# A change to a kernel

A Trainium2 kernel in raw Bass. Each change is traced through the code before it is run; then its result is given, and at the end why.

## The inputs

The reference program's inputs, by name, type and shape:

~~~text
x: float32 [4, 512, 512]
ctx_1024: float32 [4, 512, 256]
L0_attn_wq: float32 [512, 512]
L0_attn_wk: float32 [512, 512]
L0_attn_wv: float32 [512, 512]
L0_attn_wo: float32 [512, 512]
L0_attn_fq1_w: float32 [32, 32]
L0_attn_fq1_b: float32 [32]
L0_attn_fq2_w: float32 [32, 32]
L0_attn_fq2_b: float32 [32]
L0_attn_fk1_w: float32 [32, 32]
L0_attn_fk1_b: float32 [32]
L0_attn_fk2_w: float32 [32, 32]
L0_attn_fk2_b: float32 [32]
L0_attn_norm_w: float32 [32]
L0_xattn_in_proj_w: float32 [512, 256]
L0_xattn_conv_w: float32 [512, 1, 4]
L0_xattn_conv_b: float32 [512]
L0_xattn_x_proj_w: float32 [48, 512]
L0_xattn_dt_proj_w: float32 [512, 16]
L0_xattn_dt_proj_b: float32 [512]
L0_xattn_A_log: float32 [512, 16]
L0_xattn_D: float32 [512]
L0_ffn_gate_w: float32 [2048, 512]
L0_ffn_gate_b: float32 [2048]
L0_ffn_val_w: float32 [2048, 512]
L0_ffn_val_b: float32 [2048]
L0_ffn_out_w: float32 [512, 2048]
L0_ffn_out_b: float32 [512]
~~~

## The kernel

This version passes the check below. Parts that the changes do not touch are left out, as marked.

~~~python
from contextlib import ExitStack
import concourse.bass as bass
from concourse import mybir
fp32 = mybir.dt.float32
bf16 = mybir.dt.bfloat16
fp8 = mybir.dt.float8e4
ALU = mybir.AluOpType
ACT = mybir.ActivationFunctionType
AX = mybir.AxisListType
P = 128
BATCH, L, D = 4, 512, 512
CTX = 256
HEADS, DK = 16, 32
GROUPS = HEADS * DK // P
HPG = P // DK
TT = L // P
KT = D // P
N = 16
RANK = 16
TAPS = 4
# ... lines 21 to 24 left out
WPC = WCH // 3
SCALE = DK ** -0.5
# ... lines 27 to 30 left out
UNITS = 2 * N
TOTAL = BATCH * UNITS
W_IN, W_MISC, W_ATTN = 16 * 9, 16 * 9, 16 * 4
SETUP_V = 15
class Signal:
    def __init__(self, ctx, nc, name, per_row):
        self.sem = ctx.enter_context(nc.semaphore(name))
        self.per_row = per_row
    def at(self, b, n=None):
        return self.sem, b * self.per_row + (self.per_row if n is None else n)
class Banks:
    def __init__(self, ctx, nc, name, count, products):
        self.banks = [ctx.enter_context(nc.psum_tensor(f"{name}{k}", [P, 512], fp32)) for k in range(count)]
        self.full_sem = [ctx.enter_context(nc.semaphore(f"{name}{k}_full")) for k in range(count)]
        self.drained_sem = [ctx.enter_context(nc.semaphore(f"{name}{k}_drained")) for k in range(count)]
        self.place, self.order = {}, [key for key, _ in products]
        used, last = [0] * count, [-1] * count
        for i, (key, allowed) in enumerate(products):
            k = min(allowed, key=lambda k: last[k])
            assert key not in self.place
            self.place[key] = (k, used[k])
            used[k] += 1
            last[k] = i
        self.emitted = 0
    def begin(self, *key):
        assert self.order[self.emitted] == key, (self.order[self.emitted], key)
        self.emitted += 1
    def bank(self, *key):
        return self.banks[self.place[key][0]]
    def full(self, *key):
        return self.full_sem[self.place[key][0]]
    def drained(self, *key):
        return self.drained_sem[self.place[key][0]]
    def free_at(self, *key):
        k, r = self.place[key]
        return self.drained_sem[k], r
    def full_at(self, *key):
        k, r = self.place[key]
        return self.full_sem[k], r + 1
    def drained_at(self, *key):
        k, r = self.place[key]
        return self.drained_sem[k], r + 1
    def all_full_at(self, *keys):
        last = {}
        for key in keys:
            k, r = self.place[key]
            last[k] = max(last.get(k, -1), r)
        return [(self.full_sem[k], r + 1) for k, r in last.items()]
    def all_drained_at(self, *keys):
        last = {}
        for key in keys:
            k, r = self.place[key]
            last[k] = max(last.get(k, -1), r)
        return [(self.drained_sem[k], r + 1) for k, r in last.items()]
def quarters(half):
    return (2 * half, 2 * half + 1)
def front_products(b):
    return [(b, "xin", e) for e in range(KT)] + [(b, "xdbl")]
def attention_products(b):
    out = []
    for g in range(GROUPS):
        out += [(b, m, g) for m in ("q1", "q2", "k1", "k2")]
        if g + 1 < GROUPS:
            out += [(b, "q", g + 1)]
        if g:
            out += [(b, "ms", g - 1)]
        if b + 1 < BATCH and g == 2:
            out += [(b + 1, "dt", 0), (b + 1, "dt", 1)]
        out += [(b, "kfT", g), (b, "S", g, 0), (b, "S", g, 1), (b, "kv", g)]
        if g + 1 < GROUPS:
            out += [(b, "k", g + 1)]
        out += [(b, "o", g), (b, "S", g, 2), (b, "S", g, 3)]
        if g + 1 < GROUPS:
            out += [(b, "v", g + 1)]
        if b == 0 and g == 1:
            out += [(0, "gsum")]
    return out
def ffn_products(f, b):
    out = [(f, "rT")] + [(f, "xqT", k) for k in range(KT)]
    for t in range(TT):
# ... lines 111 to 115 left out
                out += [(f, "hT", t - 1, j) for j in quarters(c - 1)]
        if t:
# ... lines 118 to 136 stand in the diff
        out += on(every, [(f, "yT", t) for t in range(TT)])
        out += on(every, ffn_products(f, b if b < BATCH else None))
        if b < BATCH:
            out += on(every, [(b, "q", 0), (b, "k", 0)])
        out += on(every, [(f, "hT", TT - 1, j) for j in quarters(0)])
        if b + 1 < BATCH:
# ... lines 143 to 149 stand in the diff
    return out
FIRST_POINTS = [("r", i) for i in range(4)] + [("a", g, i) for g in range(GROUPS) for i in range(7)]
LATER_POINTS = ([("r", i) for i in range(8)]
                + [("f", t, i) for t in range(TT) for i in range(2 if t else 3)]
                + [("a", g, i) for g in range(GROUPS) for i in (0, 2, 4, 6)][:-1])
assert len(FIRST_POINTS) == len(LATER_POINTS) == UNITS
# ... lines 156 to 161 stand in the diff
def decoder_layer(nc, x, ctxT, wqT, wkT, wvT, woT, fmaps, fbias, normw, inT, convw, convb, xpT, dtpT, dtb, alog,
                  dskip, wffn, ffbias, outb, ident, ident16, id96, causal, headones, out, parts):
    ctx = ExitStack()
    with ctx:
        def sb(name, shape, dt=fp32):
            return ctx.enter_context(nc.sbuf_tensor(name, shape, dt))
        def signal(name, per_row):
            return Signal(ctx, nc, name, per_row)
        def once(name):
            return ctx.enter_context(nc.semaphore(name))
        WQ, WK, WV, WO = (sb(n, [P, KT, D]) for n in ("WQ", "WK", "WV", "WO"))
# ... lines 173 to 175 left out
        NW = sb("NW", [P, 1])
        WIN = sb("WIN", [P, CTX // P, D])
# ... lines 178 to 189 stand in the diff
        ZROW = sb("ZROW", [32, P], bf16)
        OUTB = sb("OUTB", [P, D])
        IDF = sb("IDF", [P, P])
# ... lines 193 to 203 left out
        ONEC = sb("ONEC", [P, 1])
        XBC = sb("XBC", [2 * N + RANK, L])
# ... lines 206 to 216 stand in the diff
        OT = sb("OT", [P, KT, L])
        ARENA = sb("ARENA", [P, 6144])
        CT = X1[:, 0:CTX // P, :]
        DECAY, decay_before, turn = [], [], 0
        for u in range(TOTAL):
            point = (LATER_POINTS if u >= UNITS else FIRST_POINTS)[u % UNITS]
# ... lines 223 to 237 left out
        KFN = part(3072, 512).rearrange("p (c d) -> p c d", c=TT)
        V = [part(3584 + 512 * i, 512).rearrange("p (c d) -> p c d", c=TT) for i in range(2)]
# ... lines 240 to 245 left out
        Z = part(0, 2048).rearrange("p (t d) -> p t d", t=TT)
        KVB = part(5632, 384).rearrange("p (c d) -> p c d", c=3)
        XQT = part(1024, 1024, bf16).rearrange("p (k t) -> p k t", k=KT)
        G = [part(2048 + 512 * i, 512) for i in range(2)]
        HT = part(3072, 1024, bf16).rearrange("p (k t) -> p k t", k=HK)
# ... lines 251 to 265 left out
        RSTD = sb("RSTD", [P, TT])
# ... lines 267 to 277 left out
        ABS = sb("ABS", [P, WCH])
        ASUM = sb("ASUM", [P, 3])
# ... lines 280 to 287 stand in the diff
        w_attn = once("w_attn")
        bias_parts = once("bias_parts")
# ... lines 290 to 306 left out
        u_ready = signal("u_ready", KT)
# ... lines 308 to 312 left out
        ln_ready = signal("ln_ready", KT)
        sp_step = signal("sp_step", 3 * KT)
# ... lines 315 to 331 stand in the diff
        nmr_step = signal("nmr_step", 1)
        xn_ready = signal("xn_ready", TT)
        kv_step = signal("kv_step", GROUPS)
        kv_ready = signal("kv_ready", GROUPS)
# ... lines 336 to 342 stand in the diff
        rp_step = signal("rp_step", 5)
        h_step = signal("h_step", 6 * TT)
        hr_ready = signal("hr_ready", 2 * TT)
        bias_added = signal("bias_added", 1)
        block = ctx.enter_context(nc.Block())
        @block.sync
        def _(sp):
            def context(b):
                sp.dma_start(CT, ctxT[b].rearrange("(k p) t -> p k t", p=P)).then_inc(ctx_loaded.sem, 16)
            def c_row(u):
# ... lines 353 to 361 stand in the diff
            def load_abs(i):
                if i >= len(ABS_STAGE):
                    sp.wait_ge(abs_done, i - len(ABS_STAGE) + 1)
                sp.dma_start(ABS_STAGE[i % len(ABS_STAGE)], wffn[i]).then_inc(w_abs[i % len(ABS_STAGE)], 16)
            def load_tern(j):
                before = [m for m in range(j) if tern_buffer(m) == tern_buffer(j)]
                if before:
                    sp.wait_ge(tern_done, before[-1] + 1)
                else:
                    sp.wait_ge(abs_done, WCH)
                sp.dma_start(TERN_STAGE[tern_buffer(j)], wffn[j]).then_inc(w_tern[tern_buffer(j)], 16)
            def residual_rows(b):
                if b + 1 < BATCH:
                    sp.wait_ge(*sp_step.at(b + 1, 6))
                else:
                    sp.wait_ge(*R.drained_at(b - 1, "yT", TT - 1))
                sp.dma_start(X1[:, :, :], x[b].rearrange("(t p) d -> p t d", p=P)).then_inc(x_loaded.sem, 16)
            def result_rows(f, t):
                sp.wait_ge(*R.drained_at(f, "O", t))
                sp.dma_start(out[f, t * P:(t + 1) * P, :], X2[:, t, :]).then_inc(out_stored.sem, 16)
            context(0)
# ... lines 383 to 389 stand in the diff
            for dst, src in ((IDF[:, :], ident), (IDB[:, :], ident16), (CAUSAL[:, :], causal),
                             (HONES[:, :], headones), (FM[:, :, :], fmaps),
                             (FB[:, :], fbias), (NW[:, :], normw), (OUTB[:, :], outb.partition_broadcast(P)),
                             (BIAS[:, :], ffbias)):
                sp.dma_start(dst, src).then_inc(w_misc, 16)
            for dst, src in ((WQ, wqT), (WK, wkT), (WV, wvT), (WO, woT)):
                sp.dma_start(dst[:, :, :], src.rearrange("(k p) n -> p k n", p=P)).then_inc(w_attn, 16)
            for i in range(len(ABS_STAGE)):
                load_abs(i)
# ... lines 399 to 408 stand in the diff
            sp.wait_ge(parts_stored, 16 * 3)
            for g in range(2):
# ... lines 411 to 419 stand in the diff
                if j == 15:
                    for m in range(4):
# ... lines 422 to 426 left out
            for b in range(1, BATCH):
                f = b - 1
                sp.wait_ge(*R.full_at(f, "o", GROUPS - 1))
                sp.dma_start(XB, x[b].rearrange("(t p) d -> p t d", p=P)).then_inc(xb_loaded.sem, 16)
                for j in range(UNITS):
                    if j == 10:
                        if b + 1 < BATCH:
                            sp.wait_ge(*R.drained_at(f, "yT", TT - 1))
                            context(b + 1)
                        else:
                            residual_rows(b)
                    if j in (13, 15, 18, 20):
# ... lines 439 to 446 stand in the diff
                result_rows(BATCH - 1, t)
            sp.wait_ge(*out_stored.at(BATCH - 1))
        @block.tensor
        def _(pe):
            def product(key, terms, ready=()):
                R.begin(*key)
                for r in (R.free_at(*key), *ready):
                    pe.wait_ge(*r)
                for n, (o, lhs, rhs, start) in enumerate(terms):
                    last = pe.matmul(o, lhs, rhs, start=start, stop=n == len(terms) - 1)
                last.then_inc(R.full(*key), 1)
            def over_k(o, pairs):
                return [(o, lhs, rhs, n == 0) for n, (lhs, rhs) in enumerate(pairs)]
            def xin(b, e):
                key = (b, "xin", e)
                product(key, over_k(R.bank(*key)[:, :], [(WIN[:, k, e * P:(e + 1) * P], CT[:, k, :])
                                                         for k in range(CTX // P)]),
                        [ctx_loaded.at(b)])
            def xdbl(b):
                key = (b, "xdbl")
                product(key, over_k(R.bank(*key)[0:2 * N + RANK, :], [(WXP[:, k, :], U[:, k, :]) for k in range(KT)]),
# ... lines 468 to 474 stand in the diff
                R.begin(*key)
                for r in (R.free_at(*key), *ready):
                    pe.wait_ge(*r)
                for i in range(KT):
                    last = pe.transpose(o[:, i * P:(i + 1) * P], source(i), IDF[:, :])
                last.then_inc(R.full(*key), 1)
            def normed_T(b, k):
                transposes((b, "xnT", k), lambda t: XB[:, t, k * P:(k + 1) * P], [xn_ready.at(b)])
            def qk(b, name, g):
                w, key = {"q": WQ, "k": WK}[name], (b, name, g)
                product(key, over_k(R.bank(*key)[:, :],
                                    [(w[:, k, g * P:(g + 1) * P], XNT[:, k, :]) for k in range(KT)]),
                        R.all_drained_at(*((b, "xnT", k) for k in range(KT))))
            def v(b, g):
# ... lines 489 to 492 left out
                for t in range(TT):
                    for k in range(KT):
                        last = pe.matmul(o[:, t * P:(t + 1) * P], XNT[:, k, t * P:(t + 1) * P],
                                         WV[:, k, g * P:(g + 1) * P], start=k == 0, stop=k == KT - 1)
                last.then_inc(R.full(*key), 1)
            def feature(b, i, g):
                key = (b, ("q1", "q2", "k1", "k2")[i], g)
                src, of = ((QT, "q"), (KTT, "k"))[i // 2]
                product(key, over_k(R.bank(*key)[:, :], [(FM[:, i, :], src)]), [R.drained_at(b, of, g)])
            def keys_T(b, g):
                transposes((b, "kfT", g), lambda c: KF[:, c * P:(c + 1) * P], [R.drained_at(b, "k2", g)])
            def kv(b, g):
# ... lines 505 to 509 left out
                for c in range(TT - 1):
                    last = pe.matmul(o[:, c * P:(c + 1) * P], KFN[:, c, :], V[(g + 1) % 2][:, c, :], start=True, stop=True)
                last.then_inc(R.full(*key), 1)
            def scores(b, g, h):
# ... lines 514 to 519 left out
                for c in range(TT):
                    last = pe.matmul(o[:, c * P:(c + 1) * P], KF[rows, c * P:(c + 1) * P],
                                     QF[rows, c * P:(c + 1) * P], start=True, stop=True)
                last.then_inc(R.full(*key), 1)
            def attend(b, g, pair):
# ... lines 525 to 536 left out
                for c in range(TT):
                    for h in heads:
                        rows = slice(DK * h, DK * (h + 1))
                        last = pe.matmul(o[rows, c * P:(c + 1) * P], V[(g + 1) % 2][:, c, rows],
                                         ST[h % 2][:, c * P:(c + 1) * P], start=False, stop=True,
                                         skip_group_check=True)
                if pair:
                    last.then_inc(R.full(*key), 1)
            def mean_square(b, g):
                key = (b, "ms", g)
                product(key, over_k(R.bank(*key)[:, :], [(HONES[:, :], OT[:, g, :])]), [sq_ready.at(b, g + 1)])
            def project(b, t):
                key = (b, "wo", t)
                product(key, over_k(R.bank(*key)[:, :],
                                    [(OT[:, k, t * P:(t + 1) * P], WO[:, k, :]) for k in range(KT)]),
                        [R.drained_at(b, "o", GROUPS - 1)])
            def mixer_T(b, t):
                transposes((b, "yT", t), lambda e: Z[:, e, t * P:(t + 1) * P], [yg_ready.at(b)])
            def spread_b(u):
                b, _, n = unit(u)
                if u >= 2:
                    pe.wait_ge(*dbu_done.at(0, u - 1))
                if u % UNITS == 0:
# ... lines 560 to 587 stand in the diff
                R.begin(*key)
                pe.wait_ge(*R.free_at(*key))
                pe.wait_ge(*rp_step.at(f))
                for t in range(TT):
                    last = pe.transpose(o[:, t * P:(t + 1) * P], RP[:, t, :, :].rearrange("p g r -> p (g r)"),
                                        IDB[:, :])
                last.then_inc(R.full(*key), 1)
            def rows_T(f, k):
                transposes((f, "xqT", k), lambda t: OT[:, t, k * P:(k + 1) * P], [xr_ready.at(f)])
            def up(f, t, c):
# ... lines 598 to 601 left out
                for i, m in enumerate(("G", "V")):
# ... lines 603 to 608 left out
                    for k in range(KT):
                        w = W8[:, WPC * i + 2 * k + c // 2, (c % 2) * 512:(c % 2) * 512 + 512]
                        last = pe.matmul(o, XQT[:, k, t * P:(t + 1) * P], w, start=False, stop=k == KT - 1)
                    last.then_inc(R.full(*key), 1)
# ... lines 613 to 615 left out
            def down(f, t):
# ... lines 617 to 621 left out
                pe.matmul(o[:, 0:2], ZROW[:, :], ZROW[:, 0:2], start=True, stop=False,
                          skip_group_check=True)
                for k in range(HK):
                    last = pe.matmul(o, HT[:, k, :], W8[:, 2 * WPC + k // 2, (k % 2) * 512:(k % 2) * 512 + 512],
                                     start=False, stop=k == HK - 1, skip_group_check=True)
                last.then_inc(R.full(*key), 1)
# ... lines 628 to 686 left out
            def step(b, f):
                new = b is not None
                front = new and b + 1 < BATCH
                mean_square(f, GROUPS - 1)
# ... lines 691 to 696 left out
                if new:
                    units(b, "r", 1)
                    units(b, "r", 2)
                    for k in range(KT):
# ... lines 701 to 708 stand in the diff
                units(b, "r", 6)
                scales_T(f)
# ... lines 711 to 745 left out
        def _(act):
            def drain(key, dst, src):
                act.wait_ge(*R.full_at(*key))
                act.activation(dst, src, ACT.Copy).then_inc(R.drained(*key), 1)
            def tap(b, e):
# ... lines 751 to 753 left out
                act.activation(U[:, e, :], R.bank(b, "xin", e)[:, :], ACT.Identity, bias=CB[:, e:e + 1],
                               scale=CW[:, e, TAPS - 1:TAPS]).then_inc(tap_done.sem, 1)
            def silu_u(b, e):
                act.wait_ge(*R.drained_at(b, "xin", e))
                act.activation(U[:, e, :], U[:, e, :], ACT.Silu).then_inc(u_ready.sem, 1)
            def rstd(b, i):
# ... lines 760 to 762 left out
                act.activation(RSTD[:, :], LNV[:, :], ACT.Exp, scale=-0.5).then_inc(ln_rstd[i].sem, 1)
            def step_size(b, e):
# ... lines 765 to 768 left out
                act.activation(ex, R.bank(*key)[:, :], ACT.Abs, bias=DTB[:, e:e + 1]).then_inc(dt_raw.sem, 1)
                act.activation(DT[:, e, :], R.bank(*key)[:, :], ACT.Relu, bias=DTB[:, e:e + 1])\
                   .then_inc(R.drained(*key), 1)
                act.wait_ge(*dt_raw.at(b, e + 1))
                act.activation(ex, ex, ACT.Exp, scale=-1.0).then_inc(ex_ready.sem, 1)
            def logs(b, e):
                if b:
                    act.wait_ge(*dbu_done.at(b - 1, N * (e // 2 + 1)))
                act.wait_ge(*ex_ready.at(b, e + 1))
                act.activation(DU[:, e, :], EXS[e], ACT.Square, bias=SHIFTC[:, :], scale=THIRD_ROOT)\
                   .then_inc(series_ready.sem, 1)
                act.activation(LOGS[e], EXS[e], ACT.Ln, bias=ONEC[:, :]).then_inc(ln_ready.sem, 1)
            def decay(u):
                b, h, n = unit(u)
# ... lines 783 to 785 left out
                elif decay_before[u] is not None:
                    act.wait_ge(*scan_done.at(0, decay_before[u] + 1))
                to = decay_of(u)
                for i in range(2):
# ... lines 790 to 805 stand in the diff
                    return
# ... lines 807 to 816 stand in the diff
                    for m in tern_at(j - 1):
                        ternary(m)
            def values(b, g):
                drain((b, "v", g), V[(g + 1) % 2].rearrange("p c d -> p (c d)"), R.bank(b, "v", g)[:, :])
            def first_factor(b, g, i):
                name, dst = (("q1", T1), ("k1", T2))[i]
                act.wait_ge(*R.full_at(b, name, g))
                act.activation(dst, R.bank(b, name, g)[:, :], ACT.Identity, bias=FB[:, 2:3] if i else FBS[:, :],
                               scale=1.0 if i else SCALE).then_inc(R.drained(b, name, g), 1)
# ... lines 826 to 828 left out
            def rms(b, g):
                key = (b, "ms", g)
                act.wait_ge(*R.full_at(*key))
                act.activation(OT[:, g, :], R.bank(*key)[:, :], ACT.Ln, bias=EPSC[:, :], scale=1.0 / DK)\
                   .then_inc(R.drained(*key), 1)
                act.wait_ge(*R.drained_at(*key))
                act.activation(OT[:, g, :], OT[:, g, :], ACT.Exp, scale=-0.5).then_inc(rms_ready.sem, 1)
            def gate_z(b, t):
                act.wait_ge(*nmr_step.at(b, 1))
                act.activation(Z[:, t, :], X1[:, t, :], ACT.Silu, bias=NMR[:, t:t + 1],
                               scale=RSTD[:, t:t + 1]).then_inc(sz_ready.sem, 1)
# ... lines 840 to 889 left out
            def x_proj(b):
                drain((b, "xdbl"), XBC[:, :], R.bank(b, "xdbl")[0:2 * N + RANK, :])
            def attention(b, f):
# ... lines 893 to 922 left out
                square(b, GROUPS - 1)
            def first_row():
# ... lines 925 to 936 left out
                    step_size(0, e)
                    logs(0, e - 1)
# ... lines 939 to 946 stand in the diff
                units(0, "r", 1)
                values(0, 0)
                units(0, "r", 2)
                for e in range(KT):
                    tap(1, e)
                units(0, "r", 3)
# ... lines 953 to 958 stand in the diff
                new = b is not None
                front = new and b + 1 < BATCH
                rms(f, GROUPS - 1)
                if new:
# ... lines 963 to 965 left out
                    units(b, "r", 1)
                    rstd(b, 0)
# ... lines 968 to 975 stand in the diff
                exp_and_log()
                if new:
                    normed_columns(b)
                units(b, "r", 3)
                units(b, "r", 4)
                units(b, "r", 5)
# ... lines 982 to 988 stand in the diff
                units(b, "r", 7)
                rows_T(f)
                if new:
                    for i in (10, 11, 12):
                        decay(b * UNITS + i)
                    act.preload_act_table_set("silu_and_others")
                for t in range(TT):
# ... lines 996 to 1004 left out
                    if new:
                        round_hidden(f, t)
                        if t == 1:
                            exp_and_log()
                            for i in (13, 14, 15, 16):
                                decay(b * UNITS + i)
# ... lines 1011 to 1016 stand in the diff
                    decay(b * UNITS + 17)
                    decay(b * UNITS + 18)
# ... lines 1019 to 1029 left out
            act.activation(ACOL[:, :, :], ACOL[:, :, :], ACT.Exp).then_inc(setup_a, 1)
            act.wait_ge(setup_v, 5)
            first_row()
            for b in range(1, BATCH):
                step(b, b - 1)
            step(None, BATCH - 1)
        @block.gpsimd
        def _(pool):
            def bias(f):
                pool.wait_ge(*xn2_ready.at(f))
                pool.tensor_tensor(X2[:, :, :], X2[:, :, :], OUTB[:, :].unsqueeze(1).broadcast_to([P, TT, D]),
# ... lines 1041 to 1054 stand in the diff
                    bias(u // UNITS - 1)
            bias(BATCH - 1)
        @block.vector
        def _(dve):
            def setup():
                done = 0
                def step(ins, hold=True):
                    nonlocal done
                    done += 1
                    ins.then_inc(setup_v, 1)
                    if hold:
                        dve.wait_ge(setup_v, done)
                step(dve.memset(EPSC[:, :], EPS), False)
                step(dve.memset(ONEC[:, :], 1.0), False)
                step(dve.memset(MAGICC[:, :], MAGIC), False)
                step(dve.memset(MAGICN[:, :], -MAGIC), False)
                step(dve.memset(SHIFTC[:, :], -0.75 * THIRD_ROOT), False)
                step(dve.memset(ONES, 1.0), False)
                for i in range(len(DEC)):
                    step(dve.memset(DEC[i][:, :, 0:1], 0.0), False)
                step(dve.memset(RP[:, :, :, :], 0.0), False)
                dve.wait_ge(setup_a, 1)
                step(dve.tensor_scalar(ACOL[:, :, :], ACOL[:, :, :], -1.0, None, ALU.mult), False)
                return step
            def split_biases():
                def step(ins):
                    nonlocal done
                    done += 1
                    ins.then_inc(bias_parts, 1)
# ... lines 1084 to 1090 stand in the diff
                step(dve.tensor_tensor(BREST[:, :], BREST[:, :], BPART[:, 1, :], ALU.subtract))
                step(dve.tensor_copy(BPART[:, 2, :], BREST[:, :]))
            def more_setup(step):
                dve.wait_ge(w_misc, W_MISC)
                step(dve.tensor_scalar(FBS[:, :], FB[:, 0:1], SCALE, None, ALU.mult), False)
                dve.wait_ge(w_attn, W_ATTN)
                step(dve.tensor_scalar(WO[:, :, :], WO[:, :, :], NW[:, 0:1], None, ALU.mult), False)
                step(dve.memset(ZROW[:, :], 0.0), False)
# ... lines 1099 to 1107 left out
            def normed(b, i, src, ready):
                dve.wait_ge(*ln_rstd[i].at(b))
                dst = src if i == 0 else OT
                for t in range(TT):
                    dve.tensor_scalar(dst[:, t, :], src[:, t, :], MV[:, t, 0:1], RSTD[:, t:t + 1],
                                      ALU.subtract, ALU.mult).then_inc(ready.sem, 1)
            def conv(b, e):
                dve.wait_ge(*tap_done.at(b, e + 1))
                x_in = R.bank(b, "xin", e)
                for s in range(1, TAPS):
                    if s > 1:
                        dve.wait_ge(*conv_step.at(b, e * (TAPS - 2) + s - 1))
                    ins = dve.scalar_tensor_tensor(U[:, e, s:], x_in[:, 0:L - s], CW[:, e, TAPS - 1 - s:TAPS - s],
                                                   U[:, e, s:], ALU.mult, ALU.add)
                    ins.then_inc(conv_step.sem if s < TAPS - 1 else R.drained(b, "xin", e), 1)
            def split(b):
                bc = BC3[b % 2]
                dve.wait_ge(*R.drained_at(b, "xdbl"))
                dve.tensor_copy(bc[0:32, :], XBC[0:32, :]).then_inc(split_step.sem, 1)
                dve.wait_ge(*split_step.at(b, 1))
                dve.tensor_tensor(BCR, XBC[0:32, :], bc[0:32, :], ALU.subtract).then_inc(split_step.sem, 1)
# ... lines 1129 to 1135 left out
            def softplus(b, e):
                ex, s, lg = EXS[e], DU[:, e, :], LOGS[e]
                dve.wait_ge(*series_ready.at(b, e + 1))
                dve.scalar_tensor_tensor(s, s, 1.0 - 0.75 ** 2 / 3, ex, ALU.add, ALU.mult).then_inc(sp_step.sem, 1)
                dve.wait_ge(*ln_ready.at(b, e + 1))
                dve.scalar_tensor_tensor(lg, ex, SMALL, lg, ALU.is_lt, ALU.add).then_inc(sp_step.sem, 1)
# ... lines 1142 to 1145 left out
                dve.tensor_tensor(DT[:, e, :], DT[:, e, :], s, ALU.add).then_inc(dt_ready.sem, 1)
                dve.wait_ge(*dt_ready.at(b, e + 1))
                dve.tensor_tensor(s, DT[:, e, :], U[:, e, :], ALU.mult).then_inc(du_ready.sem, 1)
            def inputs_b(u):
# ... lines 1150 to 1157 stand in the diff
            def scan(u):
                dve.wait_ge(*dbu_done.at(0, u + 1))
                dve.wait_ge(*da_ready.at(0, u + 1))
                w = flat(W[u % 4])
                dve.tensor_tensor_scan(w, flat(decay_of(u)), w, 0.0, ALU.mult, ALU.add).then_inc(scan_done.sem, 1)
            def units(b, *point):
# ... lines 1164 to 1167 left out
                if u + 1 < TOTAL:
# ... lines 1169 to 1182 left out
            def states(b, g):
# ... lines 1184 to 1188 left out
                dve.tensor_tensor(KVB[:, 1, :], KVB[:, 1, :], KVB[:, 0, :], ALU.add).then_inc(kv_step.sem, 1)
                dve.wait_ge(*kv_step.at(b, g + 1))
                dve.tensor_tensor(KVB[:, 2, :], KVB[:, 2, :], KVB[:, 1, :], ALU.add).then_inc(kv_ready.sem, 1)
# ... lines 1192 to 1201 left out
            def row_scales(f):
# ... lines 1203 to 1210 left out
                dve.tensor_scalar(SXQ[:, :], RIN[:, :], 127.0, None, ALU.mult).then_inc(q_step.sem, 1)
# ... lines 1212 to 1258 left out
            def round_hidden(f, t):
                dve.wait_ge(*h_step.at(f, 6 * (t + 1)))
                for half in range(2):
                    h = hidden_half(t, half)
                    dve.tensor_scalar(h, h, HAM[:, 3, t:t + 1], MAGIC, ALU.mult, ALU.add).then_inc(hr_ready.sem, 1)
            def result(f, t):
# ... lines 1265 to 1267 left out
                dve.scalar_tensor_tensor(X2[:, t, :], R.bank(f, "O", t)[:, :], SHO[:, t:t + 1], X2[:, t, :],
                                         ALU.mult, ALU.add).then_inc(R.drained(f, "O", t), 1)
# ... lines 1270 to 1273 left out
            def ternary_scales():
# ... lines 1275 to 1279 left out
                dve.tensor_scalar(GA127[:, :], GAM[:, :], 1.0 / 127, None, ALU.mult).then_inc(gam_step, 1)
                dve.wait_ge(gam_step, 3)
            def ternary(j):
# ... lines 1283 to 1285 left out
                dve.tensor_scalar(src, src, GAI[:, w:w + 1], MAGIC, ALU.mult, ALU.add).then_inc(tern_step, 1)
                dve.wait_ge(tern_step, 2 * j + 1)
                dve.tensor_scalar(src, src, MAGIC - 1.0, MAGIC + 1.0, ALU.max, ALU.min).then_inc(tern_step, 1)
            def residual(f, t):
# ... lines 1290 to 1292 left out
                dve.tensor_tensor(X1[:, t, :], R.bank(f, "wo", t)[:, :], X1[:, t, :], ALU.add)\
                   .then_inc(R.drained(f, "wo", t), 1)
            def gate_shift(f):
                dve.wait_ge(*ln_rstd[1].at(f))
                dve.scalar_tensor_tensor(NMR[:, :], MV[:, :, 0], -1.0, RSTD[:, :], ALU.mult, ALU.mult)\
# ... lines 1298 to 1305 stand in the diff
                    dve.wait_ge(*out_stored.at(f - 1))
                dve.tensor_tensor(X2[:, t, :], R.bank(f, "yT", t)[:, :], X1[:, t, :], ALU.add)\
# ... lines 1308 to 1313 left out
            def attention(b):
                for g in range(GROUPS):
# ... lines 1316 to 1356 left out
            def step(b, f):
# ... lines 1358 to 1433 left out
def kernel(**inputs):
# ... lines 1435 to 1439 left out
    at = {k[8:]: v for k, v in a.items() if k.startswith("L0_attn_")}
# ... lines 1441 to 1452 left out
    rows = dict(
# ... lines 1454 to 1459 left out
        dtb=columns(mx["dt_proj_b"]), alog=columns(mx["A_log"]), dskip=columns(mx["D"]),
# ... lines 1461 to 1477 left out
~~~

## The check

Each version is built for the chip and then run in the instruction-level simulator with its race detector on. The run must end, and the outputs must be finite and agree with the reference within bounds. A version can fail by a data race, a semaphore race, a deadlock, NaN or inf, wrong values, a read of memory that it has not written, or a refusal by the build. The simulator fills memory that was never written with NaN and refuses most reads of bytes that still belong to an earlier tile. The race detector takes semaphore waits and drains, with what follows from them, as order. Queue order serves between TensorE's matmuls and transposes, except in the row-tile case below; on another engine it does not order a compute instruction's write after an earlier compute instruction's read, whatever the distance. It also counts as data races, when nothing orders them, two engines on one PSUM bank and 32-partition quadrant, reads included; two matmuls from different row tiles of one tiling mode into one bank and quadrant; and two Pool instructions in which different Q7 cores both read or both write the same 16 partitions, the cores being counted from each operand's start partition. A wait on an engine's compute instruction covers its earlier compute instructions. Most reads of SBUF or PSUM bytes last written under another tensor's name are refused, padding included.

## Change 1, to the kernel above

~~~diff
--- before.py
+++ after.py
@@ -118,19 +118,19 @@
             out += [(f, "O", t - 1)]
     return out
 def all_products():
-    every, three, last = (0, 1, 2, 3), (0, 1, 2), (3,)
+    every, five, last = (0, 1, 2, 3, 4, 5), (0, 1, 2, 3, 4), (5,)
     def on(banks, keys):
         return [(key, banks) for key in keys]
     def attention(b):
-        return [(key, last if key[1] == "o" else three) for key in attention_products(b)]
+        return [(key, last if key[1] == "o" else five) for key in attention_products(b)]
     out = on(every, front_products(0) + [(0, "dt", e) for e in range(KT)] + [(0, "xnT", k) for k in range(KT)])
-    out += on(three, [(0, "q", 0), (0, "k", 0), (0, "v", 0)] + front_products(1))
+    out += on(five, [(0, "q", 0), (0, "k", 0), (0, "v", 0)] + front_products(1))
     out += attention(0)
     for b in range(1, BATCH + 1):
         f = b - 1
-        out += on(three, [(f, "ms", GROUPS - 1)])
+        out += on(five, [(f, "ms", GROUPS - 1)])
         if b < BATCH:
-            out += on(three, [(b, "dt", 2), (b, "dt", 3)])
+            out += on(five, [(b, "dt", 2), (b, "dt", 3)])
         out += on(every, [(f, "wo", t) for t in range(TT)])
         if b < BATCH:
             out += on(every, [(b, "xnT", k) for k in range(KT)])
@@ -143,7 +143,7 @@
             out += on(every, [(b + 1, "xdbl")])
         out += on(every, [(f, "hT", TT - 1, j) for j in quarters(1)])
         if b < BATCH:
-            out += on(three, [(b, "v", 0)])
+            out += on(five, [(b, "v", 0)])
         out += on(every, [(f, "O", TT - 1)])
         if b < BATCH:
             out += attention(b)
@@ -156,6 +156,8 @@
 UNIT_AT = [{p: b * UNITS + j for j, p in enumerate(LATER_POINTS if b else FIRST_POINTS)} for b in range(BATCH)]
 def unit_at(b, point):
     return None if b is None else UNIT_AT[b].get(point)
+def accumulator(u):
+    return u // N % 3
 def unit(u):
     b, j = divmod(u, UNITS)
     return b, j // N, j % N
@@ -178,12 +180,12 @@
         CW = sb("CW", [P, KT, TAPS])
         CB = sb("CB", [P, KT])
         WXP = sb("WXP", [P, KT, 2 * N + RANK])
-        WDT = sb("WDT", [2 * N + RANK, D])
         DTB = sb("DTB", [P, KT])
         ACOL = sb("ACOL", [P, KT, N])
         DSK = sb("DSK", [P, KT])
         W8 = sb("W8", [P, WCH, 1024], fp8)
         BROW = sb("BROW", [P, HID], bf16)
+        WDT = BROW[32:32 + RANK, 0:2 * D].bitcast(fp32)
         RP = sb("RP", [P, TT, 2, 64], bf16)
         RT = sb("RT", [P, TT, P], bf16)
         ONES = RT[:, 0:2, :].rearrange("p t r -> p (t r)").bitcast(fp32)
@@ -206,11 +208,11 @@
         DT = sb("DT", [P, KT, L])
         DU = sb("DU", [P, KT, L])
         BC3 = [sb(f"BC3{i}", [96, L], bf16) for i in range(2)]
-        YACC = sb("YACC", [P, KT, L])
+        ACC = [sb(f"ACC{i}", [P, 2, L]) for i in range(3)]
         U = sb("U", [P, KT, L])
         DEC = [sb(f"DEC{i}", [P, 2, L]) for i in range(4)]
         W = [sb(f"W{i}", [P, 2, L]) for i in range(4)]
-        CROW = [sb(f"CROW{i}", [P, L]) for i in range(3)]
+        CROW = [sb(f"CROW{i}", [P, L]) for i in range(2)]
         X1 = sb("X1", [P, TT, D])
         X2 = sb("X2", [P, TT, D])
         XNT = sb("XNT", [P, KT, L])
@@ -280,8 +282,7 @@
         GAM = sb("GAM", [P, 3])
         GAI = sb("GAI", [P, 3])
         GA127 = sb("GA127", [P, 3])
-        R = Banks(ctx, nc, "bank", 4, all_products())
-        Y = [ctx.enter_context(nc.psum_tensor(f"Y{i}", [P, 512], fp32)) for i in range(2)]
+        R = Banks(ctx, nc, "bank", 6, all_products())
         PB = [ctx.enter_context(nc.psum_tensor(f"PB{i}", [P, 512], fp32)) for i in range(2)]
         c_rows = nc.dram_tensor("c_rows", (BATCH, N, L), fp32).ap()
         w_in = once("w_in")
@@ -315,17 +316,16 @@
         dt_ready = signal("dt_ready", KT)
         du_ready = signal("du_ready", KT)
         y_init = signal("y_init", KT)
-        y_copied = signal("y_copied", KT)
         ot_zeroed = signal("ot_zeroed", 1)
         c_stored = signal("c_stored", 16)
-        c_loaded = [signal(f"c_loaded{i}", 0) for i in range(3)]
+        c_loaded = [signal(f"c_loaded{i}", 0) for i in range(2)]
         da_ready = signal("da_ready", UNITS)
         b_bcast = signal("b_bcast", UNITS)
         dbu_done = signal("dbu_done", UNITS)
         scan_done = signal("scan_done", UNITS)
         hc_done = signal("hc_done", UNITS)
         pair_done = signal("pair_done", UNITS // 2)
-        y_summed = signal("y_summed", UNITS // 2)
+        y_summed = signal("y_summed", 16 * (UNITS // 2))
         ln_stats = [signal(f"ln{i}_stats", 2 * TT) for i in range(3)]
         ln_log = [signal(f"ln{i}_log", 1) for i in range(3)]
         ln_rstd = [signal(f"ln{i}_rstd", 1) for i in range(3)]
@@ -336,7 +336,7 @@
         sq_ready = signal("sq_ready", GROUPS)
         rms_ready = signal("rms_ready", GROUPS)
         sz_ready = signal("sz_ready", TT)
-        yg_ready = signal("yg_ready", 1)
+        yg_ready = signal("yg_ready", 2)
         xn2_ready = signal("xn2_ready", TT)
         q_step = signal("q_step", 8)
         xr_ready = signal("xr_ready", 4)
@@ -353,9 +353,9 @@
                 b, _, n = unit(u)
                 if u % UNITS == 0:
                     sp.wait_ge(*c_stored.at(b))
-                if u >= 3:
-                    sp.wait_ge(*hc_done.at(0, u - 2))
-                sp.dma_start(CROW[u % 3][:, :], c_rows[b, n].partition_broadcast(P)).then_inc(c_loaded[u % 3].sem, 16)
+                if u >= 2:
+                    sp.wait_ge(*hc_done.at(0, u - 1))
+                sp.dma_start(CROW[u % 2][:, :], c_rows[b, n].partition_broadcast(P)).then_inc(c_loaded[u % 2].sem, 16)
             def store_c(b):
                 sp.wait_ge(*R.drained_at(b, "xdbl"))
                 sp.dma_start(c_rows[b], XBC[N:2 * N, :]).then_inc(c_stored.sem, 16)
@@ -383,7 +383,7 @@
             for dst, src in ((WIN[:, :, :], inT.rearrange("(k p) n -> p k n", p=P)),
                              (CW[:, :, :], convw), (CB[:, :], convb),
                              (WXP[:, :, :], xpT.rearrange("(k p) n -> p k n", p=P)),
-                             (WDT[2 * N:, :], dtpT), (DTB[:, :], dtb), (ACOL[:, :, :], alog), (DSK[:, :], dskip),
+                             (WDT, dtpT), (DTB[:, :], dtb), (ACOL[:, :, :], alog), (DSK[:, :], dskip),
                              (ID96[:, :], id96)):
                 sp.dma_start(dst, src).then_inc(w_in, 16)
             sp.dma_start(XB, x[0].rearrange("(t p) d -> p t d", p=P)).then_inc(xb_loaded.sem, 16)
@@ -399,10 +399,9 @@
             store_c(0)
             c_row(0)
             c_row(1)
-            c_row(2)
             sp.wait_ge(*sp_step.at(0, 3))
             context(1)
-            sp.wait_ge(bias_parts, 6)
+            sp.wait_ge(bias_parts, 7)
             for j in range(3):
                 sp.dma_start(parts[j].rearrange("g (p n) -> (g p) n", p=64), BPART[:, j, :])\
                   .then_inc(parts_stored, 16)
@@ -411,9 +410,9 @@
                 for i in range(3):
                     sp.dma_start(BROW[64 * g + 3 * i:64 * g + 3 * i + 3, :], parts[:, g, :]).then_inc(brow_loaded, 16)
             for j in range(UNITS):
-                if j + 3 == UNITS:
+                if j + 2 == UNITS:
                     store_c(1)
-                c_row(j + 3)
+                c_row(j + 2)
                 for i in abs_at(j):
                     if i + len(ABS_STAGE) < WCH:
                         load_abs(i + len(ABS_STAGE))
@@ -439,8 +438,8 @@
                         result_rows(f, (13, 15, 18, 20).index(j))
                     if b + 1 < BATCH and j == 24:
                         store_c(b + 1)
-                    if b * UNITS + j + 3 < TOTAL:
-                        c_row(b * UNITS + j + 3)
+                    if b * UNITS + j + 2 < TOTAL:
+                        c_row(b * UNITS + j + 2)
                 if b + 1 < BATCH:
                     residual_rows(b)
             for t in range(TT):
@@ -468,7 +467,7 @@
                         [u_ready.at(b)])
             def step_size(b, e):
                 key = (b, "dt", e)
-                product(key, over_k(R.bank(*key)[:, :], [(WDT[2 * N:, e * P:(e + 1) * P], XBC[2 * N:, :])]),
+                product(key, over_k(R.bank(*key)[:, :], [(WDT[:, e * P:(e + 1) * P], XBC[2 * N:, :])]),
                         [R.drained_at(b, "xdbl")])
             def transposes(key, source, ready):
                 o = R.bank(*key)
@@ -560,28 +559,12 @@
                     pe.wait_ge(*bc_parts.at(b))
                 pe.matmul(PB[u % 2][:, :], ID96[:, n:n + 1].broadcast_to([96, P]), BC3[b % 2][:, :],
                           start=True, stop=True).then_inc(b_bcast.sem, 1)
-            def sum_outputs(pair):
-                b, h, n = unit(2 * pair)
-                pe.wait_ge(*pair_done.at(0, pair + 1))
-                if n == 0 and pair:
-                    pe.wait_ge(*y_copied.at(0, 2 * (2 * pair // N)))
-                for i in range(2):
-                    last = pe.matmul(Y[i][:, :], IDF[:, :], W[(2 * pair + 1) % 4][:, i, :], start=n == 0,
-                                     stop=n == N - 2, skip_group_check=True)
-                last.then_inc(y_summed.sem, 1)
-                if n == 12:
-                    pe.wait_ge(*y_init.at(b))
-                    for i in range(2):
-                        pe.matmul(Y[i][:, :], IDF[:, :], YACC[:, 2 * h + i, :], start=False, stop=False,
-                                  skip_group_check=True)
             def units(b, *point):
                 u = unit_at(b, point)
                 if u is None:
                     return
                 if u + 2 < TOTAL:
                     spread_b(u + 2)
-                if u >= 3 and u % 2:
-                    sum_outputs((u - 3) // 2)
             def scales_T(f):
                 key = (f, "rT")
                 o = R.bank(*key)[:, :].bitcast(bf16)
@@ -701,8 +684,6 @@
                         normed_T(b, k)
                     units(b, "r", 3)
                     units(b, "r", 4)
-                else:
-                    sum_outputs(TOTAL // 2 - 1)
                 for t in range(TT):
                     mixer_T(f, t)
                 units(b, "r", 5)
@@ -790,16 +771,13 @@
                     e = 2 * h + i
                     last = act.activation(to[:, i, 1:], DT[:, e, 1:], ACT.Exp, scale=ACOL[:, e, n:n + 1])
                 last.then_inc(da_ready.sem, 1)
-            def skip_term(b):
-                if b:
+            def skip_term(b, h):
+                if h and b:
                     act.wait_ge(*yg_ready.at(b - 1))
-                for e in range(KT):
-                    act.activation(YACC[:, e, :], U[:, e, :], ACT.Identity, scale=DSK[:, e:e + 1])\
+                for i in range(2):
+                    e = 2 * h + i
+                    act.activation(ACC[(2 * b + h) % 3][:, i, :], U[:, e, :], ACT.Identity, scale=DSK[:, e:e + 1])\
                        .then_inc(y_init.sem, 1)
-            def copy_outputs(b, h):
-                act.wait_ge(*y_summed.at(b, N // 2 * (h + 1)))
-                for i in range(2):
-                    act.activation(YACC[:, 2 * h + i, :], Y[i][:, :], ACT.Copy).then_inc(y_copied.sem, 1)
             def units(b, *point):
                 u = unit_at(b, point)
                 if u is None:
@@ -807,10 +785,6 @@
                 j = u % UNITS
                 if u + 2 < TOTAL:
                     decay(u + 2)
-                if j == 17:
-                    copy_outputs(b, 0)
-                if j == 1 and b:
-                    copy_outputs(b - 1, 1)
                 if b == 0:
                     for i in abs_at(j):
                         abs_sums(i)
@@ -939,8 +913,9 @@
                 logs(0, KT - 1)
                 decay(0)
                 decay(1)
+                skip_term(0, 0)
                 normed_columns(0)
-                skip_term(0)
+                skip_term(0, 1)
                 units(0, "r", 0)
                 act.wait_ge(setup_v, SETUP_V)
                 projections(0)
@@ -953,6 +928,7 @@
                 for e in range(KT):
                     silu_u(1, e)
                 exp_and_log()
+                skip_term(1, 0)
                 x_proj(1)
                 attention(0, None)
             def step(b, f):
@@ -968,8 +944,6 @@
                     for e in (2, 3):
                         logs(b, e)
                     units(b, "r", 2)
-                else:
-                    copy_outputs(f, 1)
                 rstd(f, 1)
                 for t in range(TT):
                     gate_z(f, t)
@@ -982,7 +956,7 @@
                 rstd(f, 2)
                 units(b, "r", 6)
                 if new:
-                    skip_term(b)
+                    skip_term(b, 1)
                 else:
                     act.preload_act_table_set("silu_and_others")
                 round_rows(f)
@@ -1011,6 +985,7 @@
                             act.preload_act_table_set("silu_and_others")
                 if front:
                     silu_u(b + 1, KT - 1)
+                    skip_term(b + 1, 0)
                 if new:
                     projections(b)
                     exp_and_log()
@@ -1041,14 +1016,21 @@
                                    ALU.add).then_inc(bias_added.sem, 1)
             def outputs_c(u):
                 pool.wait_ge(*scan_done.at(0, u + 1))
-                pool.wait_ge(*c_loaded[u % 3].at(0, 16 * (u // 3 + 1)))
+                pool.wait_ge(*c_loaded[u % 2].at(0, 16 * (u // 2 + 1)))
                 w = W[u % 4][:, :, :]
-                pool.tensor_tensor(w, w, CROW[u % 3][:, :].unsqueeze(1).broadcast_to([P, 2, L]), ALU.mult)\
+                pool.tensor_tensor(w, w, CROW[u % 2][:, :].unsqueeze(1).broadcast_to([P, 2, L]), ALU.mult)\
                     .then_inc(hc_done.sem, 1)
                 if u % 2:
+                    b, h, n = unit(u)
                     even = W[(u - 1) % 4][:, :, :]
                     pool.wait_ge(*hc_done.at(0, u + 1))
                     pool.tensor_tensor(w, w, even, ALU.add).then_inc(pair_done.sem, 1)
+                    pool.wait_ge(*pair_done.at(0, u // 2 + 1))
+                    if n == 1:
+                        pool.wait_ge(*y_init.at(b, 2 * h + 2))
+                    if u > 1:
+                        pool.wait_ge(*y_summed.at(0, 16 * (u // 2)))
+                    pool.dma_start(ACC[accumulator(u)][:, :, :], w, accum_op=ALU.add).then_inc(y_summed.sem, 16)
             for u in range(TOTAL):
                 outputs_c(u)
                 if u >= UNITS and u % UNITS == 7:
@@ -1084,7 +1066,8 @@
                     dve.wait_ge(bias_parts, done)
                 done = 0
                 dve.wait_ge(w_misc, W_MISC)
-                step(dve.memset(BROW[:, :], 0.0))
+                for g in range(2):
+                    step(dve.memset(BROW[64 * g:64 * g + 32, :], 0.0))
                 step(dve.tensor_copy(BPART[:, 0, :], BIAS[:, :]))
                 step(dve.tensor_tensor(BREST[:, :], BIAS[:, :], BPART[:, 0, :], ALU.subtract))
                 step(dve.tensor_copy(BPART[:, 1, :], BREST[:, :]))
@@ -1150,8 +1133,10 @@
                 b, h, n = unit(u)
                 dve.wait_ge(*b_bcast.at(0, u + 1))
                 dve.wait_ge(*du_ready.at(b, 2 * h + 2))
-                if u >= 4:
-                    dve.wait_ge(*(y_summed if u % 2 else pair_done).at(0, (u - 4) // 2 + 1))
+                if u >= 4 and u % 2:
+                    dve.wait_ge(*y_summed.at(0, 16 * ((u - 4) // 2 + 1)))
+                elif u >= 4:
+                    dve.wait_ge(*pair_done.at(0, (u - 4) // 2 + 1))
                 dve.tensor_tensor(W[u % 4][:, :, :], DU[:, 2 * h:2 * h + 2, :],
                                   PB[u % 2][:, :].unsqueeze(1).broadcast_to([P, 2, L]), ALU.mult)\
                    .then_inc(dbu_done.sem, 1)
@@ -1298,8 +1283,10 @@
                    .then_inc(nmr_step.sem, 1)
             def gate_mixer(f):
                 dve.wait_ge(*sz_ready.at(f))
-                dve.wait_ge(*y_copied.at(f))
-                dve.tensor_tensor(Z, YACC[:, :, :], Z, ALU.mult).then_inc(yg_ready.sem, 1)
+                dve.wait_ge(*y_summed.at(f))
+                for h in range(2):
+                    dve.tensor_tensor(Z[:, 2 * h:2 * h + 2, :], ACC[(2 * f + h) % 3][:, :, :], Z[:, 2 * h:2 * h + 2, :],
+                                      ALU.mult).then_inc(yg_ready.sem, 1)
             def add_mixer(f, t):
                 dve.wait_ge(*R.full_at(f, "yT", t))
                 if t == 0 and f:
~~~

### Trace

1. The diff, hunk by hunk.
- `all_products`: general banks go from 4 to 6; "o" moves to bank 5, attention products to banks 0-4.
- `accumulator(u)` returns `u // N % 3`.
- WDT becomes `BROW[32:48, 0:1024]` viewed as fp32. YACC becomes ACC[0..2]; CROW goes from 3 to 2.
- PSUM Y[0..1] is removed and `y_copied` goes. `y_summed` has 256 per row and `yg_ready` 2.
- SP: `c_row` distance 2, `bias_parts` 7.
- PE: `sum_outputs` is removed.
- ACT: `skip_term(b, h)` per half, at new places; `copy_outputs` is removed.
- Pool: an accumulating DMA per pair.
- DVE: BROW memset in two parts, W reuse waits on `y_summed`, `gate_mixer` in two halves.

2. Space. PSUM: 6 + 2 PB = 8 banks, exactly the eight there are. SBUF per partition: YACC 8192 out, ACC 12288 in, one CROW 2048 out, WDT 2048 out; the net is 0.

3. Do the wider banks lose an order that reuse gave? Each product still waits `free_at`, so the bank itself is safe. For SBUF, QT is rewritten from (q, g+1), which PE issues after q1 and q2 of g. V[(g+1)%2] and ST are rewritten after a product that follows their readers on PE. T1 is rewritten after q1(g+1), which PE issues behind the scores that need QF. The waits in `scores` are left out. Nothing printed depends on the count 4.

4. WDT. Do the memset or the parts loads hit it? The memsets cover partitions 0-31 and 64-95. The loads write 64g+3i to +3, so rows 0-8 and 64-72. WDT holds 32-47 and is written under the name BROW by the w_in DMA; there are still nine such transfers, 144. The matmul has lhs at 32-47 and rhs `XBC[2 * N:]` at 32-47, the same row tile. `bias_parts`: 2 memsets + 5 others = 7, which is what SP waits for. The rows that the bias matmul reads are left out; if they passed row 31 of a group, rows 48-63 would be unwritten. That cannot be settled from the printed lines.

5. CROW. u=2 waits `hc_done` >= 1, so unit 0 has read slot 0. u=33 waits 32, so unit 31 is done. Pool waits 16*(u//2+1): u=2 waits 32 on slot 0. Row 0 ends at j=30 with `store_c(1)`, then c_row(32), then c_row(33); row 1 starts at 34. No gap and no repeat. The last is 127.

6. The accumulating DMA. It is issued from GpSimd, where accumulate is allowed, SBUF to SBUF, fp32 on both sides. Can two be in flight? u=1 issues; u=3 waits `y_summed` >= 16; u=127 waits 16*63 = 1008. They are serial, so no lost addition and no wait met by mixed increments. The source w is complete through `pair_done` >= u//2+1. DVE rewrites W[1] at u=5 after `y_summed` >= 16, and W[0] at u=4 after `pair_done` >= 1. Both close.

7. ACC initialisation. At u=1 the wait is `y_init` >= 2; at u=17, 4; at u=33, 6. ACT issues (0,0), (0,1), (1,0), (1,1), (2,0), so the counts rise in that order. `accumulator(33)` = 2 and (2*1+0)%3 = 2 agree.

8. ACC reuse. (1,1) takes ACC[0] from (0,0) and waits `yg_ready` >= 2, both halves of `gate_mixer(0)`. (2,0) takes ACC[1] from (0,1); h=0 has no wait, but (1,1) earlier on ACT waited for the same gate. `gate_mixer(0)` waits `y_summed` >= 256, all 16 pairs. Does a deadlock arise? (1,1) sits after units(1,"r",6), well before unit 49 needs it. Closed.

9. Who writes the U that `skip_term` reads, and what orders it? The writer is ACT's `silu_u`: `ACT.Silu).then_inc(u_ready.sem, 1)`. For skip_term(0, 0) the ACT queue has already waited on a dt product, which needs xdbl, which waits `u_ready.at(b)`. That is ordered.

10. skip_term(1, 0). The printed ACT lines run silu_u(1,0) to silu_u(1,3), `exp_and_log()`, then skip_term(1, 0), then x_proj(1). With h=0 the test `if h and b` emits no wait. Its first instruction reads U[:, 0, :], the second U[:, 1, :]. Do the waits inside `silu_u` cover it? silu_u(1,3) waits `drained` of xin 3, incremented by DVE's conv, which waits `tap_done`; the taps all precede the first silu. So that chain reaches tap(1,3), not silu_u(1,0). The first wait that would cover it is x_proj(1) on the xdbl product, and it comes after the read. Before the change the row-1 skip term stood in `step`, behind x_proj.

11. Does ACT's queue order help? The Trainium skill, on the Vector engine, measures a same-engine read-after-write as stale without a semaphore, for a ScalarE accumulator output as well, and one intervening DVE op removed it there. Here two or more ACTIVATEs intervene, so silicon may be right. The check, however, counts waits and drains as order and grants queue order to TensorE. `logs` shows the same care: three ACTIVATEs of the next `step_size` lie between the write of EXS and its read, and it still waits `ex_ready`. So the read in step 10 is unordered by the rule stated.

12. The later rows. `silu_u(b + 1, KT - 1)` stands directly before `skip_term(b + 1, 0)`. U[:, 0] and U[:, 1] were written earlier; the waits between are left out. Whether this repeats the shape cannot be settled from the printed lines.

13. The gate. Z halves 0:2 and 2:4 meet ACC[(2f+h)%3]; mixer_T waits `yg_ready` >= 2(f+1). Correct.

14. Weighing. Banks, counts, accumulators and DMAs all close. What stays open is the read of U by skip_term(1, 0) behind silu_u(1,0) and silu_u(1,1) with no semaphore between. By the stated ordering it should be reported as a data race, on every schedule. The doubt is whether the detector accepts a read after a write on ACT at that distance. The unseen BROW read is a lesser risk.

Verdict before the run: it fails with a data race (chance of passing: 42 in 100).

### Result

The version failed with a data race.

~~~text
RaceCondition: Single-core race (core 0)
READ(U) without proper synchronization with prior op WRITE(U) which is Activation instruction #66, but this READ is only synchronized with Activation instructions through #64.
Prior Instruction I-4736 : ACT Activation wait:S[bank4_drained]>=3 out=[dt.float32@U_set:[[2048, 128], [1, 512]]] in=[dt.float32@U_set:[[2048, 128], [1, 512]], 0, 1, 0] func=ActivationFunctionType.Silu  update:S[u_ready]++1
Current Instruction I-4744 : ACT Activation out=[dt.float32@ACC2_set:[[1024, 128], [1, 512]]] in=[dt.float32@U_set:[[2048, 128], [1, 512]], 0, dt.float32@DSK_set:[[4, 128], [1, 1]], 0] func=ActivationFunctionType.Identity  update:S[y_init]++1
~~~

## Trying a fix

Step 10 found this. I-4736 is silu_u(1, 0), #66, whose wait is bank4_drained >= 3; I-4744 is skip_term(1, 0), which reads U into ACC2 while ordered only through #64. One u_ready wait inside skip_term also covers step 12's later rows.

~~~diff
--- before.py
+++ after.py
@@ -773,4 +773,5 @@
                 last.then_inc(da_ready.sem, 1)
             def skip_term(b, h):
+                act.wait_ge(*u_ready.at(b))
                 if h and b:
                     act.wait_ge(*yg_ready.at(b - 1))
~~~

Every silu_u of a row is issued on ACT before either skip_term of that row, so the full count 4 * (b + 1) is reachable without deadlock, and the next row's increments come after the wait. No total or space changes. Remaining risks are faults the first one hid: left-out BROW rows in the bias matmul, the waits before the next taps rewrite U, and the accumulating DMA. These look smaller than the closed fault. Chance of passing: 77 in 100.

The patched version passed the check.

The run confirms that the wait in `skip_term` clears the reported race; the patched version was not run on a chip. It is a real cure, and every hunk of the change stays. Half 0 reads only U blocks 0 and 1, so `u_ready.at(b, 2 * h + 2)` would do; the full count also waits for blocks 2 and 3. That all later-row `silu_u` calls precede `skip_term` rests partly on left-out lines.

## Why change 1 failed

The deciding rule is the check's: on ACT, only waits and drains order a read after a write.

In the first kernel the row-1 `skip_term(b)` stood in `step`, behind `x_proj(1)`, whose bank wait follows the xdbl product and so `u_ready.at(b)`.

Chip harm is unclear: the one-intervening-op measurement in the Trainium skill is on the Vector engine, and here three Silus stand between the reported write and read.

The trace in hindsight. Steps 10 and 11 decided it and hold: step 10 found the missing wait, and step 11 applied the check's rule and kept the chip question apart.

The result settles step 14's doubt: the detector does not accept this read after a write on ACT at that distance. Step 12 rested on left-out lines; whether a later-row read was also uncovered was not tested alone, and the repair covers it. Step 4 left open the BROW rows that the bias matmul reads; the patched version keeps those lines and passed, so they did not fail the check. The 42 given was high for a fault said to hold on every schedule.

To carry over. When a read on ScalarE, or on another engine but TensorE, is moved ahead of the wait that used to order it after a producer on the same engine, check that a drain or a wait still covers the producing instruction, be it through that instruction or a later one on its engine; waits that go back only to earlier instructions do not cover it.
